# A change to a kernel

A Trainium2 kernel in raw Bass. Each change is traced through the code before it is run; then its result is given, and at the end why.

## The inputs

The reference program's inputs, by name, type and shape:

~~~text
x: float32 [8, 256, 512]
ctx_2048: float32 [8, 256, 512]
L0_xattn_Wh: float32 [4, 128, 128]
L0_xattn_wg_w: float32 [512, 512]
L0_xattn_wo_w: float32 [512, 512]
L0_xattn_gn_gamma: float32 [512]
L0_xattn_gn_beta: float32 [512]
L0_ffn_w1: float32 [1408, 512]
L0_ffn_w2: float32 [512, 1408]
L0_ffn_w3: float32 [1408, 512]
L1_xattn_Wi: float32 [1536, 16]
L1_xattn_bi: float32 [16]
L1_xattn_Wf: float32 [1536, 16]
L1_xattn_bf: float32 [16]
L1_xattn_ln_scale: float32 [512]
L1_ffn_norm_w: float32 [512]
L1_ffn_gate_w: float32 [32, 512]
L1_ffn_w13: float32 [32, 512, 512]
L1_ffn_w2: float32 [32, 256, 512]
L1_ffn_shared_gate_w: float32 [512, 256]
L1_ffn_shared_up_w: float32 [512, 256]
L1_ffn_shared_down_w: float32 [256, 512]
~~~

## The kernel

This version passes the check below. Parts that the changes do not touch are left out, as marked.

~~~python
from contextlib import ExitStack, contextmanager
import numpy as np
import concourse.bass as bass
from concourse import mybir
ALU = mybir.AluOpType
ACT = mybir.ActivationFunctionType
AX = mybir.AxisListType
F32 = mybir.dt.float32
F32R = mybir.dt.float32r
BF16 = mybir.dt.bfloat16
I32 = mybir.dt.int32
U32 = mybir.dt.uint32
ds = bass.ds
P = 128
B, S, D = 8, 256, 512
KD = D // P
# ... lines 17 to 27 left out
NH = 16
DH = D // NH
HG = P // DH
NG = NH // HG
# ... lines 32 to 36 left out
KI = FI // P
# ... lines 38 to 41 left out
        self.eng, self.sem, self.n, self.base = eng, sem, 0, 0
# ... lines 43 to 52 left out
        before = self.n
# ... lines 54 to 71 left out
    before = (r[:, None] < r[None, :]).astype(np.float32)
# ... lines 73 to 78 left out
def program(nc, a, out, upto=99):
    with ExitStack() as top:
        held = [ExitStack(), []]
        def sem(name):
            held[1].append(held[0].enter_context(nc.semaphore(name)))
            return held[1][-1]
# ... lines 85 to 94 left out
            held[:] = [ExitStack(), []]
        def scratch_dram(name, shape, dt=F32):
            return nc.dram_tensor(name, shape, dt, kind="Internal").ap()
        def psum(st, name, shape, dt=F32):
            return st.enter_context(nc.psum_tensor(name, shape, dt))
        def sbuf(st, name, shape, dt=F32):
            return st.enter_context(nc.sbuf_tensor(name, shape, dt))
        x = sbuf(top, "x_res", [P, NT, D])
        ident = sbuf(top, "ident", [P, P])
        powers = sbuf(top, "powers", [P, 2])
        x_rows = a["x"].rearrange("b (c p) d -> p (b c) d", p=P)
# ... lines 106 to 112 stand in the diff
        lent = top.enter_context(ExitStack())
        raw = lent.enter_context(nc.sbuf_tensor("raw", [P, KF * D], F32, side="right"))
        with ExitStack() as st:
            tern = {"w1": sbuf(st, "tern_w1", [P, KF * D], BF16)}
            with ExitStack() as until_ternary:
                gate_parts = (sbuf(until_ternary, "wg_hi", [P, KD, D], F32R),
                              [sbuf(until_ternary, f"xt_{p}", [P, KD, S], F32R) for p in ("hi", "lo")])
            tern.update({n: sbuf(st, f"tern_{n}", [P, KF * D], BF16) for n in ("w3", "w2")})
            vt = sbuf(st, "v_rows", [P, NT, D])
            w_mean = sbuf(st, "w_mean", [P, 3])
            turned = Turned(sem, raw, vt)
            with ExitStack() as sr:
                ffn = retention(nc, sr, lent, sem, sbuf, psum, a, x, x_rows, ctx_rows, ident, powers, tern, gate_parts, w_mean, raw, vt,
                                turned, kt_d, vc_d, upto)
            if upto >= 2:
                bit_ffn(nc, st, sem, sbuf, psum, a, x, ident, powers, turned, w_mean, early, ffn)
        clear_semaphores()
        if upto >= 3:
            tail = Tail(front, sbuf)
            rows = Rows(nc, front, sem, sbuf)
            with ExitStack() as st:
                mlstm(nc, st, sem, sbuf, psum, scratch_dram, a, x, ident, powers, early, tail, rows, kt_d, vc_d, raw, turned, ffn, upto)
            lent.close()
        if upto >= 4:
            with ExitStack() as st:
                experts(nc, st, sem, sbuf, psum, scratch_dram, y_d, a, x, ident, powers, early[2], early[3], tail, rows, out)
# ... lines 139 to 146 left out
class Norm:
# ... lines 148 to 159 left out
    def stats(self, steps, sources, eps):
        for c, src in enumerate(sources):
# ... lines 162 to 186 left out
class FfnRows:
    def __init__(self, nc, st, sem, sbuf, x, powers, w_mean, turned):
        self.nc, self.x, self.powers, self.w_mean = nc, x, powers, w_mean
        high = lambda name, shape, dt=F32: st.enter_context(nc.sbuf_tensor(name, shape, dt, side="right"))
        self.rows = high("f_xn", [P, 2, D])
        self.xn = [self.rows[:, u] for u in range(2)]
# ... lines 193 to 219 left out
    def normal(self, act, t, par):
        act.wait_ge(self.nmr_ready, t + 1)
        after(act, self.xq_ready, t - 1)
        self.nc.scalar.activation(self.xn[par][:], self.x[:, ds(t, 1), :].rearrange("p o d -> p (o d)"), ACT.Identity,
                                  bias=self.nmr[:], scale=self.norm.rstd[:, 0:1]).then_inc(self.xn_ready, 1)
# ... lines 225 to 229 left out
    def grid(self, act, t, par):
        act.wait_ge(self.xs_ready, t + 1)
        act.wait_ge(self.xn_ready, t + 1)
        self.nc.scalar.activation(self.xn[par][:], self.xn[par][:], ACT.Identity, bias=self.round_up[:],
# ... lines 234 to 244 left out
    def turn(self, sp, t, par):
        sp.wait_ge(self.xq_ready, t + 1)
        after(sp, self.u_ps, t - 1)
        sp.dma_start_transpose(self.xqt[:, par], self.xq[:, par]).then_inc(self.xqt_in[par], 16)
# ... lines 249 to 255 left out
def retention(nc, st, keep, sem, sbuf, psum, a, x, x_rows, ctx_rows, ident, powers, tern, gate_parts, w_mean, raw, vt, turned,
              kt_d, vc_d, upto):
    wt = sbuf(st, "gate_t", [P, KD, T])
    at = sbuf(st, "a_t", [P, H0 * (S + P)])
# ... lines 260 to 267 left out
    def load_raw(eng, j, dst):
        src = a[f"L0_ffn_{names[j]}"].rearrange("(j p) d -> p j d", p=P)
        eng.dma_start(dst[:].rearrange("p (j d) -> p j d", j=src.shape[1]), src).then_inc(raw_in[j], 16)
# ... lines 271 to 297 left out
    with ExitStack() as sa:
# ... lines 299 to 314 left out
        vmean = sbuf(sa, "v_mean", [P, CB, NH])
# ... lines 316 to 321 left out
        xn_ready, xt_ps, ct_ps, xt_sb, ct_sb = (sem(n) for n in ("xn_ready", "xt_ps", "ct_ps", "xt_sb", "ct_sb"))
# ... lines 323 to 329 left out
        def _(sp):
# ... lines 331 to 338 left out
            def keep_keys(b):
                sp.wait_ge(ct_sb, 2 * b + 2)
                sp.dma_start(kt_d[ds(b, 1)].rearrange("b p n -> p (b n)"),
# ... lines 342 to 377 left out
        def _(dve):
# ... lines 379 to 387 left out
            def copies(b, src_sem, counts, ring_at, dst, done):
                for c in range(CB):
                    dve.wait_ge(src_sem, 2 * b + c + 1)
                    nc.vector.tensor_copy(dst(c), ring[ring_at[c]][:].rearrange("p (k n) -> p k n", n=P)).then_inc(done, 1)
            def centre(u):
# ... lines 393 to 395 left out
                nc.vector.tensor_tensor(heads, heads, vmean[:].unsqueeze(3).to_broadcast([P, CB, NH, DH]),
# ... lines 397 to 422 left out
            def decayed(n):
                dve.wait_ge(abs_scores, n + 1)
                mine = slice(n * D, (n + 1) * D)
                return nc.vector.tensor_tensor(at[:, mine], at[:, mine], decay[:, mine], ALU.mult)
            def floored(n):
                mine = at[:, n * D:(n + 1) * D]
# ... lines 429 to 436 left out
        def _(act):
            def batch(b):
                for c in range(CB):
                    act.wait_ge(xt_ps, 2 * b + c + 1)
                    nc.scalar.copy(xt[:, :, c * P:(c + 1) * P],
                                   ring[2 * c][:].rearrange("p (k n) -> p k n", n=P)).then_inc(xt_sb, 1)
                act.wait_ge(xt_sb, 2 * b + 2)
                nc.scalar.copy(xh[:], xt[:]).then_inc(xh_ready, 1)
                for c in range(CB):
                    act.wait_ge(q_ps, 2 * b + c + 1)
                    nc.scalar.copy(qt[:, :, c * P:(c + 1) * P],
# ... lines 448 to 453 left out
            nc.scalar.copy(wht[:], ring[0][:].rearrange("p (h n) -> p h n", n=P)).then_inc(setup_sb, 1)
            act.wait_ge(setup_ps, 2)
            nc.scalar.copy(gram[:], ring[4][:].rearrange("p (h n) -> p h n", n=P)).then_inc(setup_sb, 1)
            act.wait_ge(wg_in, 16)
            nc.scalar.copy(wg_hi[:], wg[:]).then_inc(wg_split, 1)
# ... lines 459 to 463 left out
            for n in range(3):
                act.wait_ge(scored, 3 * B - 2 + n)
                nc.scalar.activation(at[:, n * D:(n + 1) * D], acc[:, n, :], ACT.Abs).then_inc(abs_scores, 1)
        @block.tensor
        def _(pe):
# ... lines 469 to 480 left out
            def turn(dst, src, done):
                for k in range(KD):
                    last = nc.tensor.transpose(dst[:, k * P:(k + 1) * P], src[:, k * P:(k + 1) * P], ident[:])
                last.then_inc(done, 1)
            def batch(b, i, u, first=False):
                for c in range(CB):
# ... lines 487 to 489 left out
                    turn(ring[2 * c], xn[:, c, :], xt_ps)
# ... lines 491 to 494 left out
                    turn(ring[2 * c + 1], cx[:, u, c, :], ct_ps)
                if first:
                    pe.wait_ge(setup_sb, 2)
                for c in range(CB):
                    pe.wait_ge(xt_sb, 2 * b + c + 1)
# ... lines 500 to 516 left out
                for n in range(2):
                    if n == 1:
                        pe.wait_ge(q_sb, 2 * b + 1)
                    for j in range(2):
                        m = 2 * n + j
                        mine = slice(m * P, (m + 1) * P)
                        for k in range(KD):
                            dst = ring[3 + n][:, j * S:(j + 1) * S]
                            nc.tensor.matmul(dst, wg_hi[:, k, mine], xh[:, k, :], start=k == 0, stop=False)
                            nc.tensor.matmul(dst, wg_hi[:, k, mine], xl[:, k, :], start=False, stop=False)
                            last = nc.tensor.matmul(dst, wg_lo[:, k, mine], xh[:, k, :], start=False, stop=k == KD - 1)
# ... lines 528 to 543 left out
    with ExitStack() as sb_:
# ... lines 545 to 563 left out
        def _(sp):
# ... lines 565 to 571 left out
            def turn_up(name, dst, done, j):
                sp.dma_start_transpose(dst[:, :, j * P:(j + 1) * P], tern[name][:, j * D:(j + 1) * D]).then_inc(done, 16)
# ... lines 574 to 587 left out
            for t in range(2):
                ffn.turn(sp, t, t)
# ... lines 590 to 613 left out
        def pv(b):
            for c in range(CB):
                for h in range(H0):
                    col = c * P
                    nc.tensor.matmul(o_bank[c][:, h * P:(h + 1) * P], at[:, h * S + col:h * S + col + P],
                                     vt[:, ds(CB * b, 1), h * P:(h + 1) * P], start=True, stop=False)
                    second = ones[:] if c == 0 else at[:, H0 * S + h * P:H0 * S + (h + 1) * P]
# ... lines 621 to 656 left out
        def _(act):
            def batch(b):
                for c in range(CB):
                    act.wait_ge(y_ps, 2 * b + c + 1)
                    for k in range(KD):
                        last = nc.scalar.activation(zt[:, c, k * P:(k + 1) * P], y_bank[c][:, k * P:(k + 1) * P],
                                                    ACT.Identity, bias=bet[:, k:k + 1], scale=gam[:, k:k + 1])
# ... lines 664 to 748 left out
def bit_ffn(nc, st, sem, sbuf, psum, a, x, ident, powers, turned, w_mean, early, ffn):
# ... lines 750 to 762 left out
    early_in = sem("f_early_in")
    d_ready, u_ps, u_used, xqt_in = ffn.d_ready, ffn.u_ps, ffn.u_used, ffn.xqt_in
    g_ps, sil_ready, hs_ready, ha_ready, hd_ready, hq_ready, o_ps, x_added = (
        sem("f_" + n) for n in ("g_ps", "sil_ready", "hs_ready", "ha_ready", "hd_ready", "hq_ready", "o_ps", "x_added"))
# ... lines 767 to 770 left out
            first(t, t % 2, t // 2)
        with eng(0, NT // 2 - 4) as i:
            for u in range(2):
                middle(2 * i + 4 + u, u, i + 2)
        for t in range(NT - 4, NT):
            last(t, t % 2, t // 2)
    @block.sync
    def _(sp):
        wraw, bias, lns, future = early
        for k, n in enumerate(("Wi", "Wf")):
# ... lines 781 to 788 stand in the diff
        def turn_h(t, par):
            sp.wait_ge(hq_ready, t + 1)
            after(sp, o_ps, t - 1)
            sp.dma_start_transpose(hqt[:, par], hq[:, par]).then_inc(hqt_in[par], 16)
        for t in range(NT):
            if t:
# ... lines 795 to 801 stand in the diff
            pool.wait_ge(hs_ready, t + 1)
            after(pool, x_added, t - 1)
            nc.gpsimd.tensor_tensor(hd2[:, par:par + 1], hdeq[:, par:par + 1], w_mean[:, 2:3], ALU.mult).then_inc(hd_ready, 1)
        def tile(t, par, m):
            inner = not isinstance(t, int)
            if inner or t + 1 < NT:
                ffn.scales(pool, t + 1, 1 - par)
            if inner or t:
                hidden_scale(t - 1, 1 - par)
            if inner or t + 3 < NT:
# ... lines 812 to 818 left out
    def _(pe):
# ... lines 820 to 832 left out
        def tile(t, par, m):
# ... lines 834 to 839 left out
            up(par, g_bank, w1t, g_ps)
# ... lines 841 to 851 left out
    def _(act):
        def grid_h(t):
            act.wait_ge(hs_ready, t + 1)
            nc.scalar.activation(hid[:], hid[:], ACT.Identity, bias=round_up[:], scale=hscl[:]).then_inc(ha_ready, 1)
        def silu(t, par):
            act.wait_ge(g_ps, t + 1)
# ... lines 858 to 873 left out
    def _(dve):
        steps = Steps(dve, dve_step)
        def integers(dst, src, done):
            nc.vector.tensor_scalar(dst, src[:], ROUND, 127.0, ALU.subtract, ALU.min).then_inc(done, 1)
# ... lines 878 to 912 left out
        for c in range(CB):
            nc.vector.tensor_scalar(ffn.rows[:, c, :], x[:, c, :], ffn.fronts[0].mv[:, c, 0:1], ffn.fronts[0].rstd[:, c:c + 1],
                                    ALU.subtract, ALU.mult)
        residual(NT - 2, 0)
class Tail:
    W = DH + 1
    def __init__(self, st, sbuf):
        n = CB * NH
        self.all = sbuf(st, "tail", [P, 4096])
        at = [0]
        def take(size):
            at[0] += size
            return self.all[:, at[0] - size:at[0]]
        heads = lambda v: v.rearrange("p (c h e) -> p c h e", c=CB, h=NH)
# ... lines 927 to 932 left out
class Rows:
    def __init__(self, nc, st, sem, sbuf):
        self.both = sbuf(st, "e_rows", [P, 4 * CB * D])
        self.xl, self.r = (self.both[:, 2 * CB * D * j:2 * CB * D * (j + 1)].rearrange("p (u c d) -> p u c d", u=2, c=CB)
# ... lines 937 to 954 left out
        pool.wait_ge(self.me_ready, b + 1)
        self.nc.gpsimd.tensor_tensor(self.rr[:, b % 2], self.me[:, b % 2], powers[:, 0:1].to_broadcast([P, CB]),
                                     ALU.pow).then_inc(self.rr_ready, 1)
def mlstm(nc, st, sem, sbuf, psum, scratch_dram, a, x, ident, powers, early, tail, rows, kt_d, vc_d, raw, turned, ffn, upto):
    BH = B * NH
    BB = B // 2
    W = DH + 1
    WIDE = 3
    negm_d = scratch_dram("negm_d", [BH, S])
    qt_d = scratch_dram("qt_d", [B, P, KD * S])
# ... lines 965 to 973 stand in the diff
    cm = raw[:, 0:2 * HG * 3 * P].rearrange("p (u j n) -> p u j n", u=2, j=HG)
    qt = raw[:, 2 * HG * 3 * P:2 * HG * 3 * P + 2 * KD * S].rearrange("p (u k n) -> p u k n", u=2, k=KD)
# ... lines 976 to 981 stand in the diff
    dm = sbuf(st, "h_d", [P, 2, HG, 3, P])
    hr = [sbuf(st, "h_raw", [P, CB, NH, W])[:], tail.raw]
    hb = tail.h
    sq, nrm, nrm2, var, rs = tail.sq, tail.nrm, tail.nrm2, tail.var, tail.rs
# ... lines 986 to 992 stand in the diff
    later, floor_t = kept[:, 0:P], kept[:, P:P + CB * BH].rearrange("p (c n) -> p c n", c=CB)
# ... lines 994 to 1000 stand in the diff
        sem("d_" + n) for n in ("soft_step", "soft_ready", "fl_in", "g_ready", "fl_ready", "t_ps", "t_sb",
                                "negm_ready", "negm_out"))
    rows_ld = [[sem(f"h_rows_ld{u}{f}") for f in range(2)] for u in range(2)]
    qk_ld = [sem(f"h_qk_ld{u}") for u in range(2)]
    v_ld = [sem(f"h_v_ld{u}") for u in range(2)]
    spread = sem("h_spread")
    (fills, dve_step, g_staged, v_staged, masked, d_ready, qk_ps, c_ready, pv_ps, h_sb, h_read, scaled,
     sq_ready, var_ready, rs_ready, factor_ready, pool_step) = (
        sem("h_" + n) for n in ("fills", "dve_step", "g_staged", "v_staged", "masked", "d_ready", "qk_ps",
                                "c_ready", "pv_ps", "h_sb", "h_read", "scaled", "sq_ready",
# ... lines 1011 to 1013 left out
    HF = NH // 2
    HH = HG // 2
    def after(eng, semaphore, value):
        if not isinstance(value, int) or value > 0:
            eng.wait_ge(semaphore, value)
    def batches(eng, first, middle, last):
        first(0, 0, 0)
        with eng(0, B // 2 - 1) as i:
            middle(2 * i + 1, i, 1)
            middle(2 * i + 2, i + 1, 0)
        last(B - 1, B // 2 - 1, 1)
    def part(n):
        return slice(BB * NH * n, BB * NH * (n + 1))
# ... lines 1027 to 1042 stand in the diff
        def values(b, u):
            sp.dma_start(cx[:, u].rearrange("p c d -> p (c d)"),
                         vc_d[ds(b, 1)].rearrange("b p n -> p (b n)")).then_inc(v_ld[u], 16)
        def decay_rows(b, u, lo, hi):
            sp.dma_start(nm[:, u, lo:hi, 0:2, :].rearrange("p h c s -> p h (c s)"),
                         negm_d[ds(b * NH + lo, hi - lo), :].rearrange("(o h) s -> o h s", o=1)
                         .partition_broadcast(P).rearrange("p o h s -> p (o h) s")).then_inc(rows_ld[u][lo // HF], 16)
        def decays(b, u):
            for f in range(2):
                decay_rows(b, u, HF * f, HF * (f + 1))
        def scores(b, u):
            sp.dma_start(qt[:, u].rearrange("p k n -> p (k n)"),
                         qt_d[ds(b, 1)].rearrange("b p n -> p (b n)")).then_inc(qk_ld[u], 16)
            sp.dma_start(kt[:, u].rearrange("p k n -> p (k n)"),
# ... lines 1057 to 1080 stand in the diff
        for u in range(2):
            sp.wait_ge(q_stored[u], 16 * (B // 2))
        store_negm(1)
        sp.wait_ge(negm_out, 32)
        with sp.Fori(0, B // 2 - 1) as i:
            for u in range(2):
                done = 2 * i + u
                sp.wait_ge(v_staged, done + 1)
                values(done + 2, u)
                sp.wait_ge(d_ready, NG * done + NG)
                decays(done + 2, u)
                sp.wait_ge(qk_ps, 2 * NG * done + 2 * NG)
                scores(done + 2, u)
        sp.dma_start(rows.nw[:], a["L1_ffn_norm_w"].rearrange("(o d) -> o d", o=1).partition_broadcast(P)
                     .rearrange("p o d -> p (o d)")).then_inc(rows.e_in, 16)
        sp.dma_start(tail.gw, a["L1_ffn_gate_w"]).then_inc(rows.e_in, 16)
    @block.gpsimd
    def _(pool):
# ... lines 1099 to 1103 left out
        def weigh(b, u):
            pool.wait_ge(h_sb, NG * b + NG)
            nc.gpsimd.tensor_tensor(hb, hr[u][:, :, :, 0:DH],
                                    lns[:].rearrange("p (h e) -> p h e", e=DH).unsqueeze(1).to_broadcast([P, CB, NH, DH]),
                                    ALU.mult).then_inc(scaled, 1)
        def finish(b, u):
            weigh(b, u)
            pool.wait_ge(var_ready, OPEN + b + 1)
            nc.gpsimd.tensor_tensor(rs.rearrange("p c h -> p (c h)"), var.rearrange("p c h -> p (c h)"),
                                    powers[:, 0:1].to_broadcast([P, CB * NH]), ALU.pow).then_inc(rs_ready, 1)
# ... lines 1114 to 1117 left out
            steps.then(nc.gpsimd.tensor_tensor(hb, hb, rs.unsqueeze(3).to_broadcast([P, CB, NH, DH]), ALU.mult))
# ... lines 1119 to 1122 left out
        with steps.loop(0, B // 2 - 1, 4) as i:
            for u in range(2):
                finish(2 * i + u, u)
        rows.powers_of(pool, powers, 0)
        weigh(B - 2, 0)
        pool.wait_ge(var_ready, OPEN + B - 1)
        nc.gpsimd.tensor_tensor(rs[:, 0], var[:, 0], powers[:, 0:1].to_broadcast([P, NH]), ALU.pow).then_inc(rs_ready, 1)
        rows.powers_of(pool, powers, 1)
    @block.scalar
    def _(act):
# ... lines 1133 to 1147 stand in the diff
            steps.then(nc.scalar.activation(soft[r], fg[r], ACT.Abs))
            steps.then(nc.scalar.activation(soft[r], soft[r], ACT.Exp, scale=-1.0))
            nc.scalar.activation(soft[r], soft[r], ACT.Ln, bias=1.0).then_inc(soft_ready, 1)
        def floors():
            act.wait_ge(fl_in, 2)
            nc.scalar.activation(fl[:], fl[:], ACT.Exp, scale=-1.0).then_inc(fl_ready, 1)
        def stage_g(b, m, u):
            after(act, c_ready, 2 * NG * (b - 1))
            nc.scalar.copy(gst[:, u], g_t[:, :, ds(b * NH, NH)]).then_inc(g_staged, 1)
        def stage_v(b, m, u):
            act.wait_ge(v_ld[u], 16 * m + 16)
            nc.scalar.copy(va[:, u, :, 0:NH, 0:DH], cx[:, u].rearrange("p c (h e) -> p c h e", e=DH)).then_inc(v_staged, 1)
        def decays(b, k, u):
# ... lines 1161 to 1165 left out
            for j in range(HG):
                h = HG * k + j
                nc.scalar.activation(dm[:, k % 2, j, 0:2, :], nm[:, u, h, 0:2, :], ACT.Exp, bias=gst[:, u, 0, h:h + 1])
                last = nc.scalar.activation(dm[:, k % 2, j, 2, :], nm[:, u, h, 2, :], ACT.Exp, bias=gst[:, u, 1, h:h + 1])
            last.then_inc(d_ready, 1)
        def take(b, k, u):
# ... lines 1172 to 1175 left out
            nc.scalar.copy(hr[u][:, :, HG * k:HG * (k + 1), :], pvb[k % 2][:, :, 0:HG, :]).then_inc(h_sb, 1)
# ... lines 1177 to 1182 left out
        def batch(b, m, u, first=False, final=False):
            for k in range(NG):
# ... lines 1185 to 1189 left out
                if first and k == 1:
                    soft_log(1)
                if first and k == 3:
                    floors()
                if k:
                    take(b, k - 1, u)
                elif not first:
                    take(b - 1, NG - 1, 1 - u)
                if k == 0 and not first:
                    square(b - 1, 1 - u)
            if not final:
# ... lines 1201 to 1218 stand in the diff
        take(B - 1, NG - 1, 1)
    @block.tensor
    def _(pe):
        def turn(b):
            u = b % 2
            for c in range(CB):
                pe.wait_ge(xn_ready, 2 * b + c + 1)
                if b >= 2:
                    pe.wait_ge(xt_sb, 2 * (b - 2) + c + 1)
# ... lines 1228 to 1243 stand in the diff
            pe.wait_ge(g_ready, n + 1)
            for c in range(CB):
                last = nc.tensor.transpose(tg[:, 0, c, r], g[r, c * P:(c + 1) * P], ident[r, r])
            last.then_inc(t_ps, 1)
        def turn_floors():
            pe.wait_ge(fl_ready, 1)
            for c in range(CB):
                last = nc.tensor.transpose(tg[:, 1, c, :], fl[:, c * P:(c + 1) * P], ident[:])
            last.then_inc(t_ps, 1)
        def spread_rows():
            pe.wait_ge(negm_ready, 1)
            pe.wait_ge(xt_sb, 2 * B)
# ... lines 1256 to 1260 left out
        def scores(b, k, u):
            n = NG * b + k
            for j in range(HG):
                if j % HH == 0:
                    after(pe, c_ready, 2 * n - 1 + j // HH)
                r = slice(DH * j, DH * (j + 1))
                nc.tensor.matmul(qk[:, j, 0:S], kt[r, u, k, 0:P], qt[r, u, k, :], start=True, stop=True)
                last = nc.tensor.matmul(qk[:, j, S:S + P], kt[r, u, k, P:S], qt[r, u, k, P:S], start=True, stop=True)
                if j % HH == HH - 1:
                    last.then_inc(qk_ps, 1)
        def values(b, k, u):
            n = NG * b + k
            pe.wait_ge(c_ready, 2 * n + 2)
            pe.wait_ge(v_staged, b + 1)
            after(pe, h_sb, n - 1)
            for j in range(HG):
                h = HG * k + j
                c = cm[:, k % 2, j, :]
                pv, near, far = pvb[k % 2], va[:, u, 0, h:h + WIDE, :], va[:, u, 1, h:h + WIDE, :]
                span = slice(j, j + WIDE)
                nc.tensor.matmul(pv[:, 0, span, :], c[:, 0:P], near, start=True, stop=True)
                nc.tensor.matmul(pv[:, 1, span, :], c[:, P:2 * P], near, start=True, stop=False)
                last = nc.tensor.matmul(pv[:, 1, span, :], c[:, 2 * P:3 * P], far, start=False, stop=True)
            last.then_inc(pv_ps, 1)
        def batch(b, m, u, first=False):
            pe.wait_ge(qk_ld[u], 32 * m + 32)
# ... lines 1287 to 1293 stand in the diff
                    values(b - 1, NG - 1, 1 - u)
            if first:
                turn_gates(1)
                turn_floors()
        def last_down():
            pe.wait_ge(last_in, 16)
            for k in range(KF):
                last = nc.tensor.matmul(last_bank, turned.hqt[:, 1, k, :], turned.w2t[:, k, :], start=k == 0, stop=k == KF - 1)
# ... lines 1302 to 1315 stand in the diff
    @block.vector
    def _(dve):
        gate_steps = Steps(dve, g_step)
        def moments(b):
            norms[b % 2].stats(a_steps, [x[:, CB * b + c, :] for c in range(CB)], LN_EPS)
        def normalise(b):
            norm = norms[b % 2]
            dve.wait_ge(norm.rstd_ready, b // 2 + 1)
            for c in range(CB):
                if b:
# ... lines 1326 to 1328 left out
        def last_residual():
            dve.wait_ge(last_ps, 1)
# ... lines 1331 to 1333 left out
        def gate_scan(n):
            r = part(n)
            dve.wait_ge(soft_ready, n + 1)
            gate_steps.then(nc.vector.scalar_tensor_tensor(soft[r], fg[r], 0.0, soft[r], ALU.min, ALU.subtract))
            gate_steps.then(nc.vector.tensor_tensor_scan(cum[r], soft[r], zero[r], 0.0, ALU.add, ALU.add))
            nc.vector.tensor_tensor(g[r], ig[r], cum[r], ALU.subtract).then_inc(g_ready, 1)
# ... lines 1340 to 1349 left out
        def mask(m, k, u):
            heads = slice(HG * k, HG * (k + 1))
            dve.wait_ge(rows_ld[u][k // 2], 16 * m + 16)
            nc.vector.tensor_tensor(nm[:, u, heads, 0::2, :], nm[:, u, heads, 0:2, :],
                                    later.unsqueeze(1).unsqueeze(1).to_broadcast([P, HG, 2, P]),
                                    ALU.add).then_inc(masked, 1)
        def first_mask(k):
            dve.wait_ge(spread, k + 1)
            heads = slice(HG * k, HG * (k + 1))
            nc.vector.tensor_copy(nm[:, 0, heads, 1, :], opening[:, heads, P:S])
            nc.vector.tensor_tensor(nm[:, 0, heads, 0::2, :], opening[:, heads].rearrange("p h (c s) -> p h c s", s=P),
# ... lines 1361 to 1372 left out
        def norms_of(b):
            dve.wait_ge(h_read, OPEN + b + 1)
            steps.then(nc.vector.scalar_tensor_tensor(nrm, nrm, M_EPS, floor_t[:, :, ds(b * NH, NH)], ALU.add, ALU.max))
            steps.then(nc.vector.reciprocal(nrm, nrm))
        def variance(b):
            dve.wait_ge(sq_ready, b + 1)
            dve.wait_ge(rs_ready, OPEN + b)
            steps.did(nc.vector.tensor_reduce(var, sq, AX.X, ALU.add))
        def scale(b):
            steps.then(nc.vector.tensor_tensor(nrm2, nrm, nrm, ALU.mult))
# ... lines 1383 to 1389 stand in the diff
                last = nc.vector.tensor_scalar(rows.xl[:, 0, c, :], x[:, c, :], rows.norm.mv[:, c, 0:1],
                                               rows.norm.rstd[:, c:c + 1], ALU.subtract, ALU.mult)
            last.then_inc(rows.xl_ready, 1)
            dve.wait_ge(rows.xl_ready, 1)
            dve.wait_ge(rows.rr_ready, 1)
            dve.wait_ge(rows.e_in, 32)
            dve.wait_ge(q_stored[1], 16 * (B // 2))
            for c in range(CB):
                last = nc.vector.scalar_tensor_tensor(rows.r[:, 0, c, :], rows.xl[:, 0, c, :], rows.rr[:, 0, c:c + 1], rows.nw[:],
                                                      ALU.mult, ALU.mult)
            last.then_inc(rows.r_ready, 1)
        def batch(b, m, u, first=False, final=False):
            for k in range(NG):
# ... lines 1403 to 1411 left out
                if final and k == 1:
                    dve.wait_ge(pool_step, 2)
                    rows.stats(dve, steps, 0, [x[:, c, :] for c in range(CB)])
# ... lines 1415 to 1418 left out
            if first:
                gate_columns(1)
                floor_columns()
                dve.wait_ge(t_sb, 3)
        a_steps = Steps(dve, a_step)
        dve.sem_inc(norms[0].var_ready, 1)
        dve.sem_inc(xn_ready, CB)
        moments(1)
        nc.vector.tensor_tensor(wraw[:, KD:2 * KD, :], wraw[:, KD:2 * KD, :], wraw[:, 2 * KD:3 * KD, :],
                                ALU.add).then_inc(w_sum, 1)
# ... lines 1429 to 1435 stand in the diff
            normalise(b)
        gate_scan(0)
        gate_columns(0)
        dve.sem_inc(h_read, OPEN)
        dve.sem_inc(var_ready, OPEN)
        first_mask(0)
        first_mask(1)
        batches(lambda lo, hi: steps.loop(lo, hi, 10), lambda *v: batch(*v, first=True), batch,
                lambda *v: batch(*v, final=True))
        nc.vector.tensor_copy(tail.floor, floor_t[:, :, (B - 1) * NH:B * NH])
        first_rows()
        dve.wait_ge(pool_step, 4)
        rows.stats(dve, steps, 1, [x[:, CB + c, :] for c in range(CB)])
def experts(nc, st, sem, sbuf, psum, scratch_dram, y_d, a, x, ident, powers, lns, count_row, tail, rows, out):
    r_d = scratch_dram("r_d", [T, D + NE + 1])
    lists = rows.nw[:].bitcast(I32)
    route = lists[:, 0:2 * ROUTES].rearrange("p (n m) -> p n m", n=2)
    unit_tile, unit_col = (lists[:, j * ROUTES:(j + 1) * ROUTES] for j in (2, 3))
    at = [0]
    def dead_rows(size):
        at[0] += size
        return rows.both[:, at[0] - size:at[0]]
# ... lines 1458 to 1477 left out
    SPLIT = 4
# ... lines 1479 to 1491 left out
    def lo_part(dst, src, hi):
        return nc.vector.tensor_tensor(dst, src, hi.bitcast(F32), ALU.subtract)
# ... lines 1494 to 1506 left out
    with ExitStack() as sr:
        xl, r, nw, rr, norm = rows.xl, rows.r, rows.nw, rows.rr, rows.norm
        xl_ready, rr_ready, r_ready = rows.xl_ready, rows.rr_ready, rows.r_ready
# ... lines 1510 to 1539 left out
        gbank = psum(sr, "e_g", [P, KI, S])
# ... lines 1541 to 1576 left out
        gwt_ps, gwt_sb, r_ps, rt_sb, l_ps, l_sb, g_ps, u_ps, sil_ready, av_ready, d_ps, added = (
            sem("e_" + n) for n in ("gwt_ps", "gwt_sb", "r_ps", "rt_sb", "l_ps", "l_sb", "g_ps", "u_ps",
# ... lines 1579 to 1629 left out
        def _(pool):
            nc.gpsimd.memset(onesb[:], 1.0).then_inc(fills, 1)
            nc.gpsimd.memset(zerob[:], 0.0).then_inc(fills, 1)
            def tail_scale():
                nc.gpsimd.tensor_tensor(tail.last_h, tail.raw[:, :, :, 0:DH],
                                        lns[:].rearrange("p (h e) -> p h e", e=DH).unsqueeze(1).to_broadcast([P, CB, NH, DH]),
                                        ALU.mult).then_inc(t_scaled, 1)
            def tail_power(c):
                pool.wait_ge(t_var, 1)
                nc.gpsimd.tensor_tensor(tail.last_rs[:, c], tail.last_var[:, c], powers[:, 0:1].to_broadcast([P, NH]),
                                        ALU.pow).then_inc(t_rs, 1)
            six = Steps(pool, sixth)
            def sixth_power(c):
                six.did(nc.gpsimd.tensor_tensor(tail.rs[:, c], tail.var[:, c], powers[:, 0:1].to_broadcast([P, NH]), ALU.pow))
            def sixth_product():
                six.settle()
                six.then(nc.gpsimd.tensor_tensor(tail.rs, tail.rs, tail.nrm, ALU.mult))
                six.did(nc.gpsimd.tensor_tensor(tail.h, tail.h, tail.rs.unsqueeze(3).to_broadcast([P, CB, NH, DH]), ALU.mult))
# ... lines 1648 to 1652 left out
            for b in range(B - 2):
                rows.powers_of(pool, powers, b + 2)
# ... lines 1655 to 1678 left out
        def _(act):
            def turned(b):
                act.wait_ge(r_ps, b + 1)
                for c in range(CB):
                    last = nc.scalar.copy(rt[:, :, S * b + c * P:S * b + (c + 1) * P],
                                          tbank[c][:].rearrange("p (k n) -> p k n", n=P))
                last.then_inc(rt_sb, 1)
            def silu(b):
                act.wait_ge(g_ps, b + 1)
                if b:
                    act.wait_ge(av_ready, b)
                nc.scalar.activation(gsil[:], gbank[:], ACT.Silu).then_inc(sil_ready, 1)
# ... lines 1691 to 1714 left out
            nc.scalar.copy(lost_t, lost_bank)
# ... lines 1716 to 1727 left out
            for e in range(2):
                act.wait_ge(w13_in[e], 16)
                nc.scalar.copy(w13p[0][:, e], w13[:, e]).then_inc(w13_hi, 1)
            act.wait_ge(xt_ps, OPEN + 1)
            nc.scalar.copy(xt[0][0][:], tbank[0][:].rearrange("p (k n) -> p k n", n=P)).then_inc(xt_hi, 1)
        @block.tensor
        def _(pe):
# ... lines 1735 to 1740 left out
            def turn(b):
                pe.wait_ge(r_ready, b + 1)
                if b:
                    pe.wait_ge(rt_sb, b)
                for c in range(CB):
                    for k in range(KD):
                        last = nc.tensor.transpose(tbank[c][:, k * P:(k + 1) * P], r[:, b % 2, c, k * P:(k + 1) * P], ident[:])
                last.then_inc(r_ps, 1)
# ... lines 1749 to 1763 left out
            def gate(b):
                if b:
                    pe.wait_ge(sil_ready, b)
                half(gbank, sg, b).then_inc(g_ps, 1)
# ... lines 1768 to 1788 left out
            turn(0)
            pe.wait_ge(gwt_sb, 1)
            score(0)
            turn(1)
# ... lines 1793 to 1795 left out
            turn(2)
# ... lines 1797 to 1799 left out
            turn(3)
            gate(1)
            score(3)
            turn(4)
            up(1)
            score(4)
            turn(5)
# ... lines 1807 to 1809 left out
            turn(6)
            gate(2)
            score(6)
            turn(7)
# ... lines 1814 to 1868 left out
        def _(dve):
# ... lines 1870 to 1880 left out
            def tail_add():
# ... lines 1882 to 1884 left out
                steps.then(nc.vector.tensor_tensor(tail.last_h, tail.last_h, tail.last_rs.unsqueeze(3).to_broadcast([P, CB, NH, DH]), ALU.mult))
# ... lines 1886 to 1888 left out
            def moments(b):
                rows.stats(dve, steps, b, [x[:, CB * b + c, :] for c in range(CB)])
# ... lines 1891 to 2112 left out
    with ExitStack() as se:
# ... lines 2114 to 2123 left out
        EARLY = 6
# ... lines 2125 to 2190 left out
        def _(sp):
# ... lines 2192 to 2208 left out
            for g, size in enumerate(PIECES):
# ... lines 2210 to 2219 left out
        def _(pe):
            def turn(n, q, s):
                pe.wait_ge(got[q][s], 16 * n + 16)
                for k in range(KD):
                    last = nc.tensor.transpose(xbank[s][:, k * P:(k + 1) * P], xg[q][s][:, k * P:(k + 1) * P], ident[:])
                last.then_inc(xt_ps, 1)
            def up(i, s, e):
                at = ds(e % SPLIT, 1)
# ... lines 2228 to 2230 left out
                for k in range(KD):
                    nc.tensor.matmul(hbank[s], hi[:, k, :], w13p[0][:, at, k, :], start=k == 0, stop=False)
                    nc.tensor.matmul(hbank[s], hi[:, k, :], w13p[1][:, at, k, :], start=False, stop=False)
                    last = nc.tensor.matmul(hbank[s], lo[:, k, :], w13p[0][:, at, k, :], start=False, stop=k == KD - 1)
# ... lines 2235 to 2240 left out
            def down(i, s, e, between=None):
                at = ds(e % SPLIT, 1)
# ... lines 2243 to 2246 left out
                for f in range(KI):
                    nc.tensor.matmul(obank[s], hi[:, f, :], w2p[0][:, at, f, :], start=f == 0, stop=False)
                    nc.tensor.matmul(obank[s], hi[:, f, :], w2p[1][:, at, f, :], start=False, stop=False)
# ... lines 2250 to 2252 left out
                for f in range(KI):
                    last = nc.tensor.matmul(obank[s], lo[:, f, :], w2p[0][:, at, f, :], start=False, stop=f == KI - 1)
                last.then_inc(eo_ps, 1)
            turn(0, 0, 1)
            def experts_of(i):
                return [code_of(pe, 2 * i + s) // STRIDE for s in range(2)]
            def rest(n, q, e, following=None):
                i = 2 * n + q
                turn_act(i, 0)
                if following:
                    turn(n + q, 1 - q, 0)
                    turn(n + q, 1 - q, 1)
# ... lines 2265 to 2279 left out
            def add_slots(c, s):
                for t in range(c * R, (c + 1) * R):
                    rows = hot_early[:, t, :] if s == 0 and t < EARLY else hot[s][:, t, :]
                    nc.tensor.matmul(tile_of(t), rows, eop[s][0], start=s == 0, stop=False)
                    nc.tensor.matmul(tile_of(t), rows, eop[s][1], start=False, stop=False)
# ... lines 2285 to 2319 left out
        def _(act):
            def weigh(i, q, s):
                nc.scalar.copy(rw[:, s:s + 1], xg[q][s][:, ds(D + column_of(act, 2 * i + s), 1)]).then_inc(rw_ready, 1)
            def turned(i, q, s):
# ... lines 2324 to 2327 left out
                nc.scalar.copy(xt[s][0][:], xbank[s].rearrange("p (k n) -> p k n", n=P)).then_inc(xt_hi, 1)
# ... lines 2329 to 2332 left out
            def turned_act(i, s):
                act.wait_ge(at_ps, OPEN + 2 * i + s + 1)
                act.wait_ge(eo_ps, OPEN + 2 * i + s - 1)
                nc.scalar.copy(avt[s][0][:], abank[s].rearrange("p (f n) -> p f n", n=P)).then_inc(at_hi, 1)
            def weights_2(e):
                act.wait_ge(x_w_ready, e + 1)
                nc.scalar.copy(w2p[0][:, e], w2[:, e]).then_inc(w2_hi, 1)
# ... lines 2340 to 2342 left out
            nc.scalar.copy(xt[1][0][:], xbank[1].rearrange("p (k n) -> p k n", n=P)).then_inc(xt_hi, 1)
# ... lines 2344 to 2346 left out
            def round_of(i, q, more=True, before=None):
# ... lines 2348 to 2355 left out
                for s in range(2):
                    act.wait_ge(eo_ps, OPEN + 2 * i + s + 1)
                    if not more:
                        nc.scalar.copy(eop[s][0], obank[s]).then_inc(eo_hi, 1)
# ... lines 2360 to 2362 left out
                    nc.scalar.copy(eo[q][s][:], obank[s]).then_inc(eo_sb, 1)
# ... lines 2364 to 2372 left out
        def _(dve):
# ... lines 2374 to 2376 left out
            def low_13(e, at, raw):
                dve.wait_ge(w13_hi, e + 1)
                lo_part(w13p[1][:, at], w13[:, raw], w13p[0][:, at]).then_inc(w13_lo, 1)
            def low_2(e, at, raw):
                dve.wait_ge(w2_hi, e + 1)
                lo_part(w2p[1][:, at], w2[:, raw], w2p[0][:, at]).then_inc(w2_lo, 1)
            def split_13(e):
                at, raw = ds(e % SPLIT, 1), ds(e % 2, 1)
                dve.wait_ge(x_w_ready, e + 1)
                nc.vector.tensor_copy(w13p[0][:, at], w13[:, raw]).then_inc(w13_hi, 1)
                low_13(e, at, raw)
            def split_2(e):
                at, raw = ds(e % SPLIT, 1), ds(e % 2, 1)
                nc.vector.tensor_copy(w2p[0][:, at], w2[:, raw]).then_inc(w2_hi, 1)
                low_2(e, at, raw)
# ... lines 2392 to 2451 left out
            def one_hot(dst, s, t0, t1):
                return nc.vector.tensor_tensor(dst, slot_lo[:, s].unsqueeze(1).to_broadcast([P, t1 - t0, P]),
# ... lines 2454 to 2506 left out
~~~

## The check

Each version is built for the chip and then run in the instruction-level simulator with its race detector on. The run must end, and the outputs must be finite and agree with the reference within bounds. A version can fail by a data race, a semaphore race, a deadlock, NaN or inf, wrong values, a read of memory that it has not written, or a refusal by the build. The simulator fills memory that was never written with NaN and refuses most reads of bytes that still belong to an earlier tile.

## Change 1, to the kernel above

~~~diff
--- before.py
+++ after.py
@@ -106,7 +106,7 @@
         y_d = [scratch_dram(f"y_d{s}", [T + P + NE, D]) for s in range(2)]
         ctx_rows = a["ctx_2048"].rearrange("b (c p) d -> p (b c) d", p=P)
         front = top.enter_context(ExitStack())
-        early = (sbuf(front, "m_wraw", [P, 3 * KD, 2 * NH]), sbuf(front, "m_bias", [2 * NH, 1]),
+        early = (sbuf(front, "m_wraw", [P, 3 * KD, 2 * NH]), sbuf(front, "m_bias", [P, 1]),
                  sbuf(front, "ln_scale", [P, D]), sbuf(front, "future", [P, P]))
         kt_d = scratch_dram("kt_d", [B, P, KD * S])
         vc_d = scratch_dram("vc_d", [B, P, CB * D])
@@ -781,8 +781,10 @@
             sp.dma_start(wraw[:, :, k * NH:(k + 1) * NH],
                          a["L1_xattn_" + n].rearrange("(k p) n -> p k n", p=P)).then_inc(early_in, 16)
         for k, n in enumerate(("bi", "bf")):
-            sp.dma_start(bias[k * NH:(k + 1) * NH, :],
-                         a["L1_xattn_" + n].rearrange("(p o) -> p o", o=1)).then_inc(early_in, 16)
+            for g in range(P // (2 * NH)):
+                at = (2 * g + k) * NH
+                sp.dma_start(bias[at:at + NH, :],
+                             a["L1_xattn_" + n].rearrange("(p o) -> p o", o=1)).then_inc(early_in, 16)
         sp.dma_start(lns[:], a["L1_xattn_ln_scale"].rearrange("(o d) -> o d", o=1).partition_broadcast(P)
                      .rearrange("p o d -> p (o d)")).then_inc(early_in, 16)
         sp.dma_start(future[:], a["consts"][:, C_FUT:C_FUT + P]).then_inc(early_in, 16)
@@ -795,7 +797,7 @@
                 turn_h(t - 1, (t - 1) % 2)
             if t + 2 < NT:
                 ffn.turn(sp, t + 2, t % 2)
-        sp.wait_ge(early_in, 96)
+        sp.wait_ge(early_in, 192)
     @block.gpsimd
     def _(pool):
         def hidden_scale(t, par):
@@ -965,9 +967,8 @@
     wraw, bias, lns, future = early
     g_t = sbuf(st, "g_t", [P, CB, BH])
     xn = ffn.rows
-    aq = rows.both[:, 0:2 * KD * S].rearrange("p (u k n) -> p u k n", u=2, k=KD)
-    ak = rows.both[:, 2 * KD * S:].rearrange("p (u k n) -> p u k n", u=2, k=KD)
-    gts = sbuf(st, "m_gts", [2 * NH, B, S])
+    aq = rows.both[:].rearrange("p (u k n) -> p u k n", u=BB, k=KD)
+    gts = sbuf(st, "m_gts", [P, 2, S])
     norms = [ffn.fronts[u].again(sem, f"ln2{u}") for u in range(2)]
     names = ("ig", "fg", "soft", "cum", "g", "m", "negm", "fl", "zero")
     ig, fg, soft, cum, g, mx, negm, fl, zero = (sbuf(st, "d_" + n, [BH, S]) for n in names)
@@ -976,6 +977,7 @@
     kt = sbuf(st, "h_kt", [P, 2, KD, S])
     cx = sbuf(st, "h_cx", [P, 2, CB, D])
     nm = sbuf(st, "h_negm", [P, 2, NH, 3, P])
+    ak = nm[:, 1].rearrange("p h c s -> p (h c s)")[:, 0:BB * KD * S].rearrange("p (u k n) -> p u k n", u=BB, k=KD)
     warm = sbuf(st, "h_warm", [P, 1])
     gst = sbuf(st, "h_g", [P, 2, CB, NH])
     va = sbuf(st, "h_v", [P, 2, CB, NH + WIDE - 1, W])
@@ -986,7 +988,7 @@
     qk = psum(st, "h_qk", [P, HG, 512])
     pvb = [psum(st, f"h_pv{i}", [P, CB, HG + WIDE - 1, W]) for i in range(2)]
     opening = qk[:].rearrange("p j (h s) -> p (j h) s", s=S)
-    gbank = [t[:].rearrange("p c h w -> p (c h w)")[0:2 * NH, 0:S] for t in pvb]
+    gbank = [t[:].rearrange("p c h w -> p (c h w)")[:, 0:S] for t in pvb]
     tg = psum(st, "d_tg", [P, 2, CB, BH])
     last_bank = tg[:].rearrange("p a c n -> p (a c n)")
     kept = psum(st, "h_kept", [P, P + CB * BH])
@@ -994,7 +996,7 @@
     w_sum, a_step, g_step, xn_ready, xt_ps, xt_sb, g_ps, g_sb = (
         sem("m_" + n) for n in ("w_sum", "a_step", "g_step", "xn_ready", "xt_ps", "xt_sb", "g_ps", "g_sb"))
     last_in, last_ps, last_added = (sem("m_last_" + n) for n in ("in", "ps", "added"))
-    kt_in = [sem(f"m_kt_in{u}") for u in range(2)]
+    kt_in = sem("m_kt_in")
     q_stored = [sem(f"m_q_stored{u}") for u in range(2)]
     rows_in = [sem(f"d_rows_in{n}") for n in range(2)]
     soft_step, soft_ready, fl_in, g_ready, fl_ready, t_ps, t_sb, negm_ready, negm_out = (
@@ -1027,16 +1029,18 @@
     @block.sync
     def _(sp):
         def keys(b):
-            sp.dma_start(ak[:, b % 2].rearrange("p k n -> p (k n)"),
-                         kt_d[b:b + 1].rearrange("b p n -> p (b n)")).then_inc(kt_in[b % 2], 16)
+            sp.dma_start(ak[:, b % BB].rearrange("p k n -> p (k n)"),
+                         kt_d[b:b + 1].rearrange("b p n -> p (b n)")).then_inc(kt_in, 16)
         def store_q(b):
             sp.wait_ge(xt_sb, 2 * b + 2)
             sp.dma_start(qt_d[b:b + 1].rearrange("b p n -> p (b n)"),
-                         aq[:, b % 2].rearrange("p k n -> p (k n)")).then_inc(q_stored[b % 2], 16)
-        def gate_rows(b):
-            sp.wait_ge(g_sb, b + 1)
-            for k, dst in enumerate((ig, fg)):
-                sp.dma_start(dst[NH * b:NH * (b + 1), :], gts[NH * k:NH * (k + 1), b, :]).then_inc(rows_in[b // BB], 16)
+                         aq[:, b % BB].rearrange("p k n -> p (k n)")).then_inc(q_stored[b % 2], 16)
+        def gate_rows(n):
+            sp.wait_ge(g_sb, n + 1)
+            for j in range(BB):
+                for k, dst in ((1, fg), (0, ig)):
+                    at, b = 2 * NH * j + NH * k, BB * n + j
+                    sp.dma_start(dst[NH * b:NH * (b + 1), :], gts[at:at + NH, n, :]).then_inc(rows_in[n], 16)
         def store_negm(n):
             sp.wait_ge(negm_ready, n + 1)
             sp.dma_start(negm_d[part(n), :], negm[part(n), :]).then_inc(negm_out, 16)
@@ -1057,24 +1061,26 @@
                          kt_d[ds(b, 1)].rearrange("b p n -> p (b n)")).then_inc(qk_ld[u], 16)
         keys(0)
         sp.dma_start_transpose(turned.hqt[:, 1], turned.hq[:, 1]).then_inc(last_in, 16)
-        keys(1)
-        for b in range(B - 1):
+        for b in range(1, BB):
+            keys(b)
+        for b in range(BB):
             store_q(b)
-            if b + 2 < B:
-                sp.wait_ge(g_ps, b + 1)
-                keys(b + 2)
-            gate_rows(b)
-            if b == 5:
-                store_negm(0)
-                sp.wait_ge(q_stored[0], 16)
-                sp.wait_ge(last_ps, 1)
-                scores(0, 0)
-                values(0, 0)
+        gate_rows(0)
+        sp.wait_ge(g_ps, 1)
+        for b in range(BB, B):
+            keys(b)
+        sp.wait_ge(q_stored[0], 16 * (BB // 2))
+        sp.wait_ge(last_ps, 1)
+        scores(0, 0)
+        values(0, 0)
+        for b in range(BB, B - 1):
+            store_q(b)
+        store_negm(0)
         store_q(B - 1)
         sp.wait_ge(negm_out, 16)
         decay_rows(0, 0, HF, NH)
         sp.sem_inc(rows_ld[0][0], 16)
-        gate_rows(B - 1)
+        gate_rows(1)
         values(1, 1)
         scores(1, 1)
         decays(1, 1)
@@ -1133,15 +1139,16 @@
         steps = Steps(act, soft_step)
         def queries(b):
             u = b % 2
-            if b >= 2:
-                act.wait_ge(q_stored[u], 16 * (b // 2))
+            if b >= BB:
+                act.wait_ge(q_stored[u], 16 * (BB // 2))
+                act.wait_ge(g_ps, 1)
             for c in range(CB):
                 act.wait_ge(xt_ps, 2 * b + c + 1)
-                nc.scalar.copy(aq[:, u, :, c * P:(c + 1) * P],
+                nc.scalar.copy(aq[:, b % BB, :, c * P:(c + 1) * P],
                                qk[:, 2 * u + c, :].rearrange("p (k n) -> p k n", n=P)).then_inc(xt_sb, 1)
-        def gates(b):
-            act.wait_ge(g_ps, b + 1)
-            nc.scalar.activation(gts[:, b, :], gbank[b % 2], ACT.Identity, bias=bias[:]).then_inc(g_sb, 1)
+        def gates(n):
+            act.wait_ge(g_ps, n + 1)
+            nc.scalar.activation(gts[:, n, :], gbank[n], ACT.Identity, bias=bias[:]).then_inc(g_sb, 1)
         def soft_log(n):
             r = part(n)
             act.wait_ge(rows_in[n], 2 * BB * 16)
@@ -1201,18 +1208,19 @@
                 stage_v(b + 1, m + u, 1 - u)
             if first:
                 act.wait_ge(t_sb, 3)
-        queries(0)
-        for b in range(1, B):
+        for b in range(BB):
             queries(b)
-            if b == B - 3:
-                soft_log(0)
-            gates(b - 1)
+        gates(0)
+        queries(BB)
+        soft_log(0)
+        for b in range(BB + 1, B):
+            queries(b)
         act.wait_ge(t_sb, 1)
         stage_g(0, 0, 0)
         act.wait_ge(g_staged, 1)
         nc.scalar.activation(warm[:], gst[:, 0, 0, 0:1], ACT.Exp)
         decays(0, 0, 0)
-        gates(B - 1)
+        gates(1)
         act.wait_ge(fills, 1)
         stage_v(0, 0, 0)
         batches(act.Fori, lambda *v: batch(*v, first=True), batch, lambda *v: batch(*v, final=True))
@@ -1228,16 +1236,15 @@
                 for k in range(KD):
                     last = nc.tensor.transpose(qk[:, 2 * u + c, k * P:(k + 1) * P], xn[:, c, k * P:(k + 1) * P], ident[:])
                 last.then_inc(xt_ps, 1)
-        def gates(b):
-            u = b % 2
-            pe.wait_ge(kt_in[u], 16 * (b // 2) + 16)
-            pe.wait_ge(xt_sb, 2 * b + 2)
-            if b >= 2:
-                pe.wait_ge(g_sb, b - 1)
+        def gates(n):
+            pe.wait_ge(kt_in, 16 * BB * (n + 1))
+            pe.wait_ge(xt_sb, 2 * BB * (n + 1))
             for k in range(2 * KD):
                 kk = (k + KD) % (2 * KD)
-                last = nc.tensor.matmul(gbank[u], wraw[:, kk, :], aq[:, u, kk, :] if kk < KD else ak[:, u, kk - KD, :],
-                                        start=k == 0, stop=k == 2 * KD - 1)
+                for j in range(BB):
+                    last = nc.tensor.matmul(gbank[n][2 * NH * j:2 * NH * (j + 1)], wraw[:, kk, :],
+                                            aq[:, j, kk, :] if kk < KD else ak[:, j, kk - KD, :],
+                                            start=k == 0, stop=k == 2 * KD - 1)
             last.then_inc(g_ps, 1)
         def turn_gates(n):
             r = part(n)
@@ -1287,7 +1294,7 @@
             for k in range(NG):
                 scores(b, k, u)
                 if first and k == 1:
-                    pe.wait_ge(g_sb, B)
+                    pe.wait_ge(g_sb, 2)
                 if k:
                     values(b, k - 1, u)
                 elif not first:
@@ -1302,14 +1309,15 @@
             last.then_inc(last_ps, 1)
         turn(0)
         pe.wait_ge(w_sum, 1)
-        for b in range(1, B):
+        for b in range(1, BB):
             turn(b)
-            gates(b - 1)
-            if b == 2:
-                last_down()
+        gates(0)
+        last_down()
+        for b in range(BB, B):
+            turn(b)
         turn_gates(0)
         spread_rows()
-        gates(B - 1)
+        gates(1)
         pe.wait_ge(masked, 2)
         batches(pe.Fori, lambda *v: batch(*v, first=True), batch, batch)
         values(B - 1, NG - 1, 1)
@@ -1383,7 +1391,7 @@
             steps.then(nc.vector.scalar_tensor_tensor(var, var, 1.0 / DH, nrm2, ALU.mult, ALU.mult))
             nc.vector.tensor_scalar(var, var, M_EPS, None, ALU.add).then_inc(var_ready, 1)
         def first_rows():
-            dve.wait_ge(g_ps, B)
+            dve.wait_ge(g_ps, 2)
             dve.wait_ge(q_stored[0], 16 * (B // 2))
             dve.wait_ge(rows.norm.rstd_ready, 1)
             for c in range(CB):
@@ -1429,7 +1437,7 @@
         gate_steps.did(nc.vector.memset(zero[:], 0.0))
         gate_steps.did(nc.vector.tensor_copy(later, future[:]))
         for b in range(1, B):
-            if b + 1 == B - 1:
+            if b == BB + 1:
                 last_residual()
             if b + 1 < B:
                 moments(b + 1)
~~~

### Trace

1. Hunks in order. Constants: B=8, S=256, KD=4, CB=2, BB=4, NH=16, BH=128.
 - `m_bias` grows from [32,1] to [128,1], filled by 8 DMAs. The `early_in` wait goes 96→192.
 - `aq` takes all of `rows.both` (4 slots). `ak` moves into `nm[:, 1]` (4 slots). `gts` becomes [128,2,256].
 - `gbank` covers all 128 partitions of the two `pvb` banks, and `kt_in` becomes one semaphore.
 - SP: keys, query stores and gate rows are regrouped by halves, and `scores(0,0)`/`values(0,0)` and `store_negm(0)` move.
 - ACT: `queries`, `gates` and `soft_log(0)` are regrouped. PE: `gates(n)` runs four output slices, and `last_down` moves. DVE: `g_ps` wait 8→2, and `last_residual` moves from b=6 to b=5.

2. Bias. P//(2*NH)=4, at=(2g+k)*16, which gives 0,32,64,96 for bi and 16,48,80,112 for bf, so all 128 rows are written. Count: 2 weights + 8 biases + `lns` + `future` = 12, and 12*16=192. The old 6*16=96 matches the same list. Partition 32j+16k carries gate k of slice j, the layout that `gate_rows` reads.

3. Shapes. `rows.both` has 4*2*512=4096 columns and `aq` needs 4*4*256=4096. `nm[:, 1]` has 16*3*128=6144 and `ak` takes 4096. `gbank`: `pvb` has 2*6*33=396 fp32 columns and 256 are used, inside one bank. The activation has [128,256] in and out with a [128,1] bias, legal for ScalarE reading PSUM. `gts` falls from 8 KiB to 2 KiB per partition, so space shrinks.

4. Do the four interleaved accumulations in one bank destroy each other? `gbank[n][2 * NH * j:2 * NH * (j + 1)]` begins at 0,32,64,96 with M=32, one quadrant each. Each group's `start=k == 0` clears bits over the bank × the quadrants it writes only. The Trainium skill's PSUM page states that groups in different quadrants of one bank are independent, and that different column tiles may write the same bank at once. All use K=128 from partition 0, so row tiles do not differ. Each slice has 8 matmuls, k=0 starting and k=7 stopping. Output partition starts 0/32/64/96 are legal column tiles. The increment is on the last matmul, and matmuls complete in program order on that engine.

5. PE inputs. n=0: `kt_in` ≥ 64, and only keys 0..3 can have been issued since keys 4..7 stand behind `sp.wait_ge(g_ps, 1)`, so 64 means all four landed. `xt_sb` ≥ 8 is queries 0..3. n=1: 128 and 16, the totals. No partial count of mixed DMAs can satisfy either wait.

6. Overwriting `ak`: keys(4) hits slot 0 after `g_ps` 1, when `gates(0)` has finished reading. Overwriting `aq`: queries(4) waits `q_stored[0]` ≥ 32 (stores 0 and 2) and `g_ps` 1; queries(5) waits `q_stored[1]` ≥ 32 (stores 1 and 3). Can store 4 help fill the 32? It waits `xt_sb` ≥ 10, which follows queries(4), so it cannot. queries(6) and (7) reuse slots 2 and 3, already covered by those waits.

7. `nm[:, 1]` against its real use. `decays(1, 1)` follows `gate_rows(1)`, which waits `g_sb` 2, hence ACT after `g_ps` 2, hence PE done with `ak`. `decay_rows(0, 0, ...)` and `first_mask` touch only u=0. The DVE mask of u=1 waits `rows_ld[1]`. The early loads are ordered.

8. Could `nm[:, 1]` or the shifted buffers lie on memory that `last_down` still reads (`turned.hqt`, `turned.w2t`)? `Turned(sem, raw, vt)` has its body left out, and `vt` is released. After `front`'s early part, tail 16 KiB, rows about 18, g_t 1, gts 2, nine d_ buffers 9, kt 8 and cx 8 put `nm` near 62 KiB and `nm[:, 1]` near 86. `vt` ends near 3*KF+32 KiB, which reaches 86 only for KF of 18 or more; KF is not printed. `raw` stays lent, and its first new write, `scores(0, 0)`, still follows `sp.wait_ge(last_ps, 1)`. The printed lines show no collision.

9. Gate rows. `gate_rows(0)` issues 4*2=8 DMAs =128, equal to `2 * BB * 16`. Row b=BB*n+j matches slot b%4=j. k=0 goes to ig and k=1 to fg, as the columns of `wraw`.

10. Deadlock walk, first half. ACT does queries 0..3 needing `xt_ps` 1..8. PE does turns 0..3 needing DVE's `dve.sem_inc(xn_ready, CB)` and normalise 1..3, and `xt_sb` up to 4. PE `gates(0)` needs SP keys 0..3, issued before any SP wait. ACT `gates(0)` then gives `g_sb` 1, and SP, having stored 0..3, continues. `last_down` needs `last_in`, issued second on SP. DVE waits `last_ps` at b=5, before which it has supplied normalise 4, more than `last_down` needs. No cycle.

11. Second half. ACT `soft_log(0)` after queries(4) waits for rows already issued. SP stores 4..6, then `store_negm(0)` waits `negm_ready`. That comes after DVE's `gate_scan(0)`, behind normalise(7), which needs turns and queries, none of which needs SP past store 3. PE turn(7), `turn_gates(0)` and `spread_rows` (`xt_sb` 16) progress, so `store_negm(0)` and store 7 complete. The exact line incrementing `negm_ready` is left out. PE `gates(1)` runs before `masked` 2, ACT's `gates(1)` follows `decays(0,0,0)`, whose mask rests on `spread`, issued earlier.

12. `last_residual` at b=5 still precedes moments(7), issued at b=6, which reads the rows it updates. `tg` is next written by `turn_gates(0)` after `g_ready`, later than the residual on DVE. `gates(1)` writes `pvb[1]`, unused till then, so dropping the old `g_sb` wait leaves no hazard. `values` waits `g_sb` 2 before touching either bank.

13. `scores(0,0)` reads qt_d[0] after `q_stored[0]` 32. `scores(1,1)` reads qt_d[1]: SP saw `xt_sb` 16 in store 7, and ACT queries(5) had waited `q_stored[1]` 32, so store 1 landed. `first_rows` writes xl[:,0], slot 0 of `aq`, after `g_ps` 2 and `q_stored[0]` 64. r[:,0] is slot 2 (batch 6), also under `q_stored[0]` 64. The new overlap closes.

14. Weighing. No printed fault survives. The riskiest new access is the early `keys` load into `nm[:, 1]`. Its reuse closes with `sp.wait_ge(g_sb, n + 1)` in `gate_rows(1)`, while its placement against `turned` rests on the estimate of step 8. The four-quadrant accumulation agrees with the bank × quadrant rule. The forecast is that it passes.

Verdict before the run: it passes the check (chance of passing: 80 in 100).

### Result

The version passed the check. It also gave the right result on a Trainium2 chip.

## Why change 1 passed

A near version failed with a semaphore race:

~~~text
SemaphoreRace: Activation (I-3261) waits for semaphore $212 m_q_stored0 >= 16, which can be met by SP (I-2994) (incremented it to 16) and also by SP (I-2998) (incremented it to 32): on hardware the wait may pass after either.
~~~

From that version to this one:

~~~diff
--- before.py
+++ after.py
@@ -1070,5 +1070,5 @@
         for b in range(BB, B):
             keys(b)
-        sp.wait_ge(q_stored[0], 16)
+        sp.wait_ge(q_stored[0], 16 * (BB // 2))
         sp.wait_ge(last_ps, 1)
         scores(0, 0)
@@ -1141,5 +1141,5 @@
             u = b % 2
             if b >= BB:
-                act.wait_ge(q_stored[u], 16 * ((b - BB) // 2 + 1))
+                act.wait_ge(q_stored[u], 16 * (BB // 2))
                 act.wait_ge(g_ps, 1)
             for c in range(CB):
~~~

The change gives the queries four slots, so `queries(4)` overwrites slot 0 and `queries(5)` slot 1, and by then two stores of each parity may have been issued without a wait on their `q_stored` semaphore between them. Stores 0 and 2 both add 16 to `q_stored[0]`, and neither waits for the other to finish. `act.wait_ge(q_stored[u], 16 * (BB // 2))` asks for 32, the whole sum of those two stores. Store 4 cannot help fill it, since it waits for `xt_sb` 10, which `queries(4)` supplies after its own wait. Stores 1, 3 and 5 stand in the same relation to `queries(5)`.

The near version used `16 * ((b - BB) // 2 + 1)`, which is 16 at b = 4. The message names an Activation wait on `m_q_stored0 >= 16` that SP's increment to 16 or to 32 can meet; by the order of the printed `store_q` calls these are stores 0 and 2. The message supplies the rule that rejects that wait. The Trainium skill's page on DMA gives the chip reason: a DMA raises its semaphore engine by engine, so two in flight on one semaphore can reach 16 before either has landed. Slot 0 could then be overwritten while store 0 still reads it (not run). The SP wait before `scores(0, 0)` was raised to 32 as well; at 16 it had the same weakness, though the message names only Activation.

The trace in hindsight. The forecast was right. Step 6 decided it: it counts stores 0 and 2 for 32, stores 1 and 3 for the other semaphore, and excludes store 4 through `xt_sb` 10. Step 13 extends this to the SP read of `qt_d`. Step 14 ranks the `keys` load into `nm[:, 1]` as riskiest, while the near version broke on the query stores that step 6 had closed. Step 8 rested on an estimate, with `KF` and the body of `Turned` left out; step 11 rested on the unprinted increment of `negm_ready`. The pass settles both doubts for the simulator, and the right result on the chip agrees with it. The chip result also supports step 4's four accumulation groups in one bank, one per quadrant.

To carry over. When a ring is deepened so that several DMAs sharing one semaphore can be in flight, check that each increment of that semaphore which a wait does not count is ordered after that wait or after the increments that the wait counts.
